# A change to a kernel

A Trainium2 kernel in Tile. Each change is traced through the code before it is run; then its result is given, and at the end why.

## The inputs

From the reference program:

~~~python
kernel_name = 'mk_xattn_ffn_d4_seqx_r8_c1eb67'
~~~

The reference program's inputs, by name, type and shape:

~~~text
x: float32 [4, 256, 256]
ctx_2048: float32 [4, 1601, 256]
pos_BxS2: int32 [4, 1601]
itok_BxS_4096_4607: int32 [4, 256]
L0_xattn_W_qkv: float32 [768, 256]
L0_xattn_W_o: float32 [256, 256]
L0_xattn_beta_q: float32 []
L0_xattn_beta_k: float32 []
L0_xattn_gate: float32 []
L0_xattn_log_tau: float32 []
L0_ffn_W1: float32 [8, 256, 512]
L0_ffn_b1: float32 [8, 512]
L0_ffn_W2: float32 [8, 512, 512]
L0_ffn_b2: float32 [8, 512]
L0_ffn_W3: float32 [8, 512, 256]
L0_ffn_b3: float32 [8, 256]
L0_ffn_Wg: float32 [256, 8]
L0_ffn_bg: float32 [8]
L1_xattn_Wq: float32 [2048, 256]
L1_xattn_Wk: float32 [512, 256]
L1_xattn_Wv: float32 [512, 256]
L1_xattn_Wo: float32 [256, 2048]
L1_xattn_q_norm_w: float32 [128]
L1_xattn_k_norm_w: float32 [128]
L1_ffn_weight: float32 [256, 256]
L1_ffn_scale_weight: float32 [256]
L1_ffn_bias: float32 [256]
L2_xattn_q_w: float32 [256, 256]
L2_xattn_q_b: float32 [256]
L2_xattn_k_w: float32 [256, 256]
L2_xattn_k_b: float32 [256]
L2_xattn_v_w: float32 [256, 256]
L2_xattn_v_b: float32 [256]
L2_xattn_k_img_w: float32 [256, 256]
L2_xattn_k_img_b: float32 [256]
L2_xattn_v_img_w: float32 [256, 256]
L2_xattn_v_img_b: float32 [256]
L2_xattn_o_w: float32 [256, 256]
L2_xattn_o_b: float32 [256]
L2_xattn_norm_q_w: float32 [256]
L2_xattn_norm_k_w: float32 [256]
L2_xattn_norm_k_img_w: float32 [256]
L2_ffn_Wg: float32 [256, 8]
L2_ffn_W1: float32 [8, 256, 352]
L2_ffn_W3: float32 [8, 256, 352]
L2_ffn_W2: float32 [8, 352, 256]
L2_ffn_sw1: float32 [256, 352]
L2_ffn_sw3: float32 [256, 352]
L2_ffn_sw2: float32 [352, 256]
L3_xattn_Wq: float32 [256, 2048]
L3_xattn_Wk: float32 [256, 512]
L3_xattn_Wv: float32 [256, 512]
L3_xattn_Wo: float32 [2048, 256]
L3_xattn_q_norm_w: float32 [128]
L3_xattn_k_norm_w: float32 [128]
L3_ffn_w_gate: float32 [256, 8]
L3_ffn_w_gate_up: float32 [8, 256, 256]
L3_ffn_w_down: float32 [8, 128, 256]
L3_ffn_w_sh_gate_up: float32 [256, 1024]
L3_ffn_w_sh_down: float32 [512, 256]
~~~

## The kernel

This version passes the check below. Parts that the changes do not touch are left out, as marked.

~~~python
import math
from contextlib import ExitStack, contextmanager
import concourse.bass as bass
import concourse.tile as tile
from concourse import mybir
from concourse._compat import with_exitstack
from concourse.masks import make_identity, make_upper_triangular
F32 = mybir.dt.float32
I32 = mybir.dt.int32
AF = mybir.ActivationFunctionType
ALU = mybir.AluOpType
AX = mybir.AxisListType
P = 128
B = 4
S = 256
D = 256
NC_ = 2
NJ = B * S // P
NCTX = 1601
IMG = 257
TXT = NCTX - IMG
E = 8
TOPK0 = 54
KVH, GRP, HD = 4, 4, 128
# ... lines 25 to 32 left out
LOWEST = -3.4e38
# ... lines 34 to 37 left out
PI2_B = 0.0019340515136718750
PI2_C = 2.0 * PI - PI2_A - PI2_B
def chunks(n):
    return [(o, min(P, n - o)) for o in range(0, n, P)]
@with_exitstack
def kernel_body(ctx: ExitStack, tc: tile.TileContext, A, out: bass.AP):
    nc = tc.nc
    pp = ctx.enter_context(tc.tile_pool(name="persist", bufs=1))
    sm = ctx.enter_context(tc.tile_pool(name="small", bufs=4))
    pools = {}
    def ps_tile(shape, tag):
        return pools["ps"].tile(shape, F32, tag=tag, name=tag, bufs=pools[tag])
    def ps_sc():
        return ps_tile([P, 2, 512], "sc")
    def ps_tr():
        return ps_tile([P, 512], "tr")
    def ps_acc():
        return ps_tile([P, 512], "acc")
# ... lines 56 to 63 stand in the diff
                    pools[k] = st.enter_context(
                        tc.tile_pool(name=k + "pool", bufs=bufs, space=getattr(bass.MemoryType, space))
                    )
            yield
    def wslot():
        return pools["w"].tile([P, 4096], F32, tag="w", name="w")
    turn = [0]
    def evac(o, i, engines="av"):
        e = engines[turn[0] % len(engines)]
        turn[0] += 1
        if e == "v":
            nc.vector.tensor_copy(o, i)
        else:
            nc.scalar.copy(o, i)
    X = []
    for j in range(NJ):
        xj = pp.tile([P, D], F32, tag=f"x{j}", name=f"x{j}")
        nc.sync.dma_start(xj, A["x"][j * P : (j + 1) * P, :])
        X.append(xj)
    ident = pp.tile([P, P], F32, tag="ident", name="ident")
    make_identity(nc, ident)
# ... lines 85 to 89 left out
    nc.sync.dma_start(cst, A["consts"])
    hmask, invf = cst[:, 0:8], cst[:, 8:72]
    def rsqrt(dst, src, mul, eps, n, k):
        t = small([P, E], "rsq_t")
        nc.vector.tensor_scalar(t[:n, :k], src, mul, eps, ALU.mult, ALU.add)
        nc.gpsimd.tensor_tensor(dst, t[:n, :k], mhalf[:n, :k], ALU.pow)
    def layernorm(nat=None):
        halves = []
        for hf in range(2):
            xt = pp.tile([P, NC_, 512], F32, tag="xlnT", name="xlnT", bufs=3)
            for pr in range(2):
                ps = ps_tr()
                pv = ps.rearrange("p (c t) -> p c t", c=NC_)
                for tt in range(2):
                    j = hf * 4 + pr * 2 + tt
                    st = small([P, 6], "bnst")
                    nc.vector.bn_stats(st, X[j])
                    mv = small([P, 2], "bnmv")
                    nc.vector.bn_aggr(mv, st)
                    rstd = small([P, 1], "rstd")
                    rsqrt(rstd, mv[:, 1:2], 1.0, 1e-5, P, 1)
                    xl = nat[j] if nat is not None else small([P, D], "xl", 2)
                    nc.vector.tensor_scalar(xl, X[j], mv[:, 0:1], rstd, ALU.subtract, ALU.mult)
                    for c in range(NC_):
                        nc.tensor.transpose(pv[:, c, tt * P : (tt + 1) * P], xl[:, c * P : (c + 1) * P], ident)
                evac(xt[:, :, pr * S : (pr + 1) * S], pv)
            halves.append(xt)
        return halves
    def xtok(xT, j, c):
        return xT[j // 4][:, c, (j % 4) * P : (j % 4 + 1) * P]
    def load_ctxT(b):
        t = pools["c"].tile([P, NC_, NCTX], F32, tag="ctxT", name="ctxT")
        nc.sync.dma_start(t, A["ctxT"][b])
        return t
    def residual(j, ps):
        nc.vector.tensor_tensor(X[j], ps, X[j], ALU.add)
    def bc(ap, n):
        return ap.unsqueeze(2).to_broadcast([P, NJ, n])
    def router(pool, xT, wg, bias=None):
        ps = ps_acc()
        pv = ps[:, 0 : NJ * E].rearrange("p (j e) -> p j e", e=E)
        for j in range(NJ):
            for c in range(NC_):
                nc.tensor.matmul(pv[:, j, :], xtok(xT, j, c), wg[:, c, :], start=(c == 0), stop=(c == NC_ - 1))
        lg = pool.tile([P, NJ, E], F32, tag="lg", name="lg")
        if bias is None:
            nc.vector.tensor_copy(lg, pv)
        else:
            nc.vector.tensor_tensor(lg, pv, bias.unsqueeze(1).to_broadcast([P, NJ, E]), ALU.add)
        mx = small([P, NJ], "rt_mx")
        nc.vector.tensor_reduce(mx, lg, AX.X, ALU.max)
        nc.vector.tensor_tensor(lg, lg, bc(mx, E), ALU.subtract)
        nc.scalar.activation(lg, lg, AF.Exp)
        s = small([P, NJ], "rt_s")
        nc.vector.tensor_reduce(s, lg, AX.X, ALU.add)
        nc.vector.reciprocal(s, s)
        pr = pool.tile([P, NJ, E], F32, tag="probs", name="probs")
        nc.vector.tensor_tensor(pr, lg, bc(s, E), ALU.mult)
        return pr
    def first_max(pool, p, tag):
        mx = small([P, NJ], tag + "_m")
        nc.vector.tensor_reduce(mx, p, AX.X, ALU.max)
        oh = pool.tile([P, NJ, E], F32, tag=tag, name=tag)
        nc.vector.tensor_tensor(oh, p, bc(mx, E), ALU.is_equal)
        nc.vector.tensor_tensor(oh, oh, revi.unsqueeze(1).to_broadcast([P, NJ, E]), ALU.mult)
        w = small([P, NJ], tag + "_w")
        nc.vector.tensor_reduce(w, oh, AX.X, ALU.max)
        nc.vector.tensor_tensor(oh, oh, bc(w, E), ALU.is_equal)
        return mx, oh
# ... lines 159 to 169 left out
    def topk_attention(xT):
        with (
            tc.tile_pool(name="l0a", bufs=2) as pool,
            tc.tile_pool(name="l0a1", bufs=1) as one,
        ):
            w = wslot()
            nc.sync.dma_start(w[:, 0:1024], A["l0a_w"])
            wq = w[:, 0:512].rearrange("p (c o) -> p c o", c=NC_)
            wo = w[:, 512:1024].rearrange("p (c o) -> p c o", c=NC_)
# ... lines 179 to 192 left out
            ch = chunks(NCTX)
            for b in range(B):
# ... lines 195 to 201 left out
                QT = pool.tile([P, NC_, S], F32, tag="QT", name="QT")
                ps = ps_acc()
                pv = ps.rearrange("p (c t) -> p c t", c=NC_)
# ... lines 205 to 212 left out
                PT = pool.tile([P, len(ch), S], F32, tag="PT", name="PT")
                rs = []
                for tt in range(2):
                    sc = pool.tile([P, NCTX], F32, tag="sc", name="sc")
                    for o in range(0, NCTX, 1024):
                        wd = min(1024, NCTX - o)
                        st = ps_sc()
# ... lines 220 to 226 left out
                        nc.scalar.copy(sc[:, o : o + wd], st.rearrange("p a b -> p (a b)")[:, :wd])
                    rounds = -(-TOPK0 // 8)
                    m8 = small([P, rounds, 8], "m8", 2)
                    work = pool.tile([P, NCTX], F32, tag="work", name="work")
                    src = sc
                    for r in range(rounds):
                        nc.vector.max(m8[:, r, :], src)
                        if r < rounds - 1:
                            nc.vector.match_replace(work, m8[:, r, :], src, LOWEST)
                            src = work
                    last = TOPK0 - 1
                    thr = m8[:, last // 8, last % 8 : last % 8 + 1]
                    nm = small([P, 1], "nm")
                    nc.vector.tensor_scalar_mul(nm, m8[:, 0, 0:1], -1.0)
                    pe = pool.tile([P, NCTX], F32, tag="pe", name="pe")
                    nc.scalar.activation(pe, sc, AF.Exp, bias=nm)
                    s = small([P, 1], "s0")
                    nc.vector.scalar_tensor_tensor(pe, sc, thr, pe, ALU.is_ge, ALU.mult, accum_out=s)
                    nc.vector.reciprocal(s, s)
                    rs.append(s)
                    transpose_rows(pe, ch, lambda c0, c1, n: PT[:n, c0:c1, tt * P : (tt + 1) * P], "a")
                OT = pool.tile([P, NC_, S], F32, tag="OT", name="OT")
                ps = ps_acc()
                pv = ps.rearrange("p (c t) -> p c t", c=NC_)
                for c in range(NC_):
                    for k, (o, n) in enumerate(ch):
                        nc.tensor.matmul(
                            pv[:, c, :], cn[:n, k, c * P : (c + 1) * P], PT[:n, k, :],
                            start=(k == 0), stop=(k == len(ch) - 1),
                        )
                nc.scalar.copy(OT, pv)
                for tt in range(2):
                    j = b * 2 + tt
                    ps = ps_acc()
                    for c in range(NC_):
                        nc.tensor.matmul(
                            ps[:, :D], OT[:, c, tt * P : (tt + 1) * P], wo[:, c, :],
                            start=(c == 0), stop=(c == NC_ - 1),
                        )
                    nc.vector.scalar_tensor_tensor(X[j], ps[:, :D], rs[tt], X[j], ALU.mult, ALU.add)
    def transpose_rows(src, ch, dst, engines):
        for c0 in range(0, len(ch), 4):
            group = ch[c0 : c0 + 4]
            ps = ps_tr()
            pv = ps.rearrange("p (c t) -> p c t", c=4)
            for i, (o, n) in enumerate(group):
                nc.tensor.transpose(pv[:n, i, :], src[:, o : o + n], ident)
            full = sum(n == P for _, n in group)
            if full:
                evac(dst(c0, c0 + full, P), pv[:, 0:full, :], engines)
            if full < len(group):
                n = group[-1][1]
                evac(dst(c0 + full, c0 + full + 1, n), pv[:n, full : full + 1, :], engines)
    def dense_moe(xT):
        with (
            tc.tile_pool(name="l0f", bufs=2) as pool,
            tc.tile_pool(name="l0f1", bufs=1) as one,
        ):
            wg = one.tile([P, NC_, E], F32, tag="wg", name="wg")
            nc.sync.dma_start(wg, A["l0f_wg"])
            bg = one.tile([P, E], F32, tag="bg", name="bg")
            nc.sync.dma_start(bg, A["l0f_bg"].partition_broadcast(P))
            b12 = one.tile([P, 2, E, 4], F32, tag="b12", name="b12")
            nc.sync.dma_start(b12, A["l0f_b12"])
            b3 = one.tile([P, E, D], F32, tag="b3", name="b3")
            nc.sync.dma_start(b3, A["l0f_b3"].partition_broadcast(P))
            probs = router(one, xT, wg, bg)
            _, _, comb = top2(one, probs)
            for e in range(E):
                w = wslot()
                nc.sync.dma_start(w, A["l0f_w"][e])
# ... lines 298 to 300 left out
                for hf in range(2):
                    h = xT[hf]
                    for layer, (wt, kc) in enumerate(((w1, 2), (w2, 4))):
                        nx = pool.tile([P, 4, 512], F32, tag=f"h{layer}", name=f"h{layer}")
                        for hc in range(4):
                            ps = ps_acc()
                            for k in range(kc):
                                nc.tensor.matmul(
                                    ps, wt[:, k, hc * P : (hc + 1) * P], h[:, k, :], start=(k == 0), stop=(k == kc - 1)
                                )
                            nc.scalar.activation(nx[:, hc, :], ps, AF.Gelu, bias=b12[:, layer, e, hc : hc + 1])
                        h = nx
                    for t in range(4):
                        j = hf * 4 + t
                        ps = ps_tr()
                        for k in range(4):
                            nc.tensor.matmul(
                                ps[:, :D], h[:, k, t * P : (t + 1) * P], w3[:, k, :], start=(k == 0), stop=(k == 3)
                            )
                        cw = comb[:, j, e : e + 1]
                        nc.vector.scalar_tensor_tensor(X[j], ps[:, :D], cw, X[j], ALU.mult, ALU.add)
# ... lines 322 to 353 stand in the diff
                    q = one.tile([P, m * 64], F32, tag="ang_q", name="ang_q")
                    nc.vector.tensor_tensor(
                        r.rearrange("p (c f) -> p c f", c=m),
                        pf[:, c0 : c0 + m].unsqueeze(2).to_broadcast([P, m, 64]),
                        invf.unsqueeze(1).to_broadcast([P, m, 64]), ALU.mult,
                    )
                    nc.vector.tensor_scalar(q, r, 1.0 / (2.0 * PI), MAGIC, ALU.mult, ALU.add)
                    nc.vector.tensor_scalar_add(q, q, -MAGIC)
                    for part in (PI2_A, PI2_B, PI2_C):
# ... lines 363 to 522 stand in the diff
            nc.sync.dma_start(w[:, 0:512], A["l1f_w"])
            wt = w[:, 0:512].rearrange("p (c o) -> p c o", c=NC_)
            sb = one.tile([P, 2, D], F32, tag="sb", name="sb")
            nc.sync.dma_start(sb, A["l1f_sb"].partition_broadcast(P))
            ws = one.tile([P, NC_, D], F32, tag="ws", name="ws")
            nc.vector.tensor_tensor(ws, wt, sb[:, 0, :].unsqueeze(1).to_broadcast([P, NC_, D]), ALU.mult)
            for j in range(NJ):
                ps = ps_acc()
                for c in range(NC_):
                    nc.tensor.matmul(ps[:, :D], xtok(xT, j, c), ws[:, c, :], start=(c == 0), stop=(c == NC_ - 1))
                nc.gpsimd.tensor_tensor(X[j], X[j], sb[:, 1, :], ALU.add)
                residual(j, ps[:, :D])
    def image_text(xT):
        ch = chunks(NCTX)
        nch = len(ch)
        mixed = TXT // P
        half = TXT - mixed * P
        G4 = NH2 // 4
        VW = HD2 + 1
        SEGS = [(0, 512), (512, 512), (1024, TXT - 1024), (TXT, IMG)]
        quads = [ch[i : i + 4] for i in range(0, nch, 4)]
        with (
            tc.tile_pool(name="l2a", bufs=2) as pool,
            tc.tile_pool(name="l2a1", bufs=1) as one,
        ):
            w = one.tile([P, 3072], F32, tag="w", name="w")
            nc.sync.dma_start(w, A["l2a_w"])
            wtx = w[:, 0:1024].rearrange("p (c o) -> p c o", c=NC_)
            wim = w[:, 1024:2048].rearrange("p (c o) -> p c o", c=NC_)
            wq = w[:, 2048:2560].rearrange("p (c o) -> p c o", c=NC_)
            wo = w[:, 2560:3072].rearrange("p (c o) -> p c o", c=NC_)
            nwk = one.tile([P, 3, D], F32, tag="nwk", name="nwk")
            for kind, lo, hi in ((0, 0, P), (1, 0, half), (1, half, P), (2, 0, P)):
                src = A["l2a_kvp"][1 if kind == 2 or lo else 0, 2 * D :]
                nc.sync.dma_start(nwk[lo:hi, kind, :], src.partition_broadcast(hi - lo))
            kvb = one.tile([2, 2 * D], F32, tag="kvb", name="kvb")
            nc.sync.dma_start(kvb, A["l2a_kvp"][:, 0 : 2 * D])
            flags = one.tile([2, 3, P], F32, tag="flags", name="flags")
            for kind, lo, hi, k in ((0, 0, P, 0), (1, 0, half, 0), (1, half, P, 1), (2, 0, P, 1)):
# ... lines 562 to 566 left out
            nc.sync.dma_start(qp, A["l2a_qp"].partition_broadcast(P))
            nc.vector.tensor_scalar_mul(qp[:, 1, :], qp[:, 1, :], HD2**-0.5)
            kpads = []
            for i, kind in enumerate((0, 0, 1, 2)):
                t = one.tile([P, NH2, 32], F32, tag=f"kpad{i}", name=f"kpad{i}")
                nc.gpsimd.memset(t, 0.0)
                for lo, hi, k in [[(0, P, 0)], [(0, half, 0), (half, P, 1)], [(0, P, 1)]][kind]:
                    nc.gpsimd.memset(t[lo:hi, :, HD2 + k : HD2 + k + 1], 1.0)
                kpads.append(t)
            qpads, vbufs = [], []
            for i in range(2):
                t = one.tile([P, 2, NH2, 32], F32, tag=f"qpad{i}", name=f"qpad{i}")
                nc.gpsimd.memset(t, 0.0)
                qpads.append(t)
                t = one.tile([P, nch + 1, NH2 * VW + 16], F32, tag=f"vbuf{i}", name=f"vbuf{i}")
                nc.gpsimd.memset(t, 1.0)
                nc.gpsimd.memset(t[half:, mixed, :], 0.0)
                nc.gpsimd.memset(t[:half, nch, :], 0.0)
                vbufs.append(t)
            state = {}
            def rms(src, n):
                sq = pool.tile([P, D], F32, tag="sq", name="sq", bufs=1)
                ss = small([P, 1], "ss1")
                nc.scalar.activation(sq[:n], src, AF.Square, accum_out=ss[:n])
                rs = small([P, 1], "rs1")
                rsqrt(rs[:n], ss[:n], 1.0 / D, 1e-6, n, 1)
                return rs
            def heads(ap):
                return ap.rearrange("p (h d) -> p h d", h=NH2)
            def produce(b):
                ctxT = load_ctxT(b)
                KT = pool.tile([P, G4, NCTX], F32, tag="KT", name="KT")
                V, Q = vbufs[b % 2], qpads[b % 2]
                QT = pool.tile([P, G4, S], F32, tag="QT0", name="QT0")
                state[b] = (KT, V, Q, QT)
                for tt in range(2):
                    ps = ps_tr()
                    for c in range(NC_):
                        nc.tensor.matmul(
                            ps[:, :D], xtok(xT, b * 2 + tt, c), wq[:, c, :], start=(c == 0), stop=(c == NC_ - 1)
                        )
                    kb = pool.tile([P, D], F32, tag="kb", name="kb")
                    nc.vector.tensor_tensor(kb, ps[:, :D], qp[:, 0, :], ALU.add)
                    rs = rms(kb, P)
                    nc.gpsimd.memset(Q[:, tt, :, HD2 : HD2 + 2], 0.0)
                    nc.vector.scalar_tensor_tensor(
                        Q[:, tt, :, 0:HD2], heads(kb), rs, heads(qp[:, 1, :]), ALU.mult, ALU.mult
                    )
                    yield
                    tr = ps_tr().rearrange("p (g t) -> p g t", g=G4)
# ... lines 617 to 621 left out
                for k, (o, n) in enumerate(ch):
# ... lines 623 to 632 left out
                    kv = pool.tile([P, 2 * D], F32, tag="kv", name="kv")
                    nc.scalar.copy(kv[:n], ps[:n])
                    rs = rms(kv[:n, 0:D], n)
# ... lines 636 to 643 left out
                    tr = ps_tr().rearrange("p (g t) -> p g t", g=G4)
# ... lines 645 to 649 left out
            def maxima(b, g):
                KT, _, Q, QT = state[b]
                for tt in range(2):
                    mx = small([P, 4, 3], "mx3")
# ... lines 654 to 671 left out
            def attend(b, g):
                KT, V, Q, _ = state[b]
                tr = ps_tr()
# ... lines 675 to 678 left out
                QT = pool.tile([P, S], F32, tag="QT1", name="QT1")
                evac(QT, tr[:, 0:S], "a")
                acc = ps_acc().rearrange("p (k t) -> p k t", k=2)
                if g == 0:
                    state["ob"] = pool.tile([P, 2, D], F32, tag="ob", name="ob", bufs=1)
                ob = state["ob"]
                began = set()
                def values(k0, pt):
                    for k in range(k0, min(k0 + 2, nch)):
                        n = ch[k][1]
                        kind = (k >= mixed) + (k > mixed)
                        for a, at in [[(0, k)], [(0, k), (1, nch)], [(1, k)]][kind]:
                            for j in range(4):
                                h = g * 4 + j
                                nc.tensor.matmul(
                                    acc[32 * j : 32 * j + 32, a, :], V[:n, at, h * VW : h * VW + 32], pt[:n, j, k - k0, :],
                                    start=(j not in began), stop=(k == nch - 1), skip_group_check=True,
                                )
                                began.add(j)
                waiting = None
                for k0 in range(0, nch, 2):
# ... lines 700 to 712 left out
                    if waiting is not None:
                        values(*waiting)
                    waiting = (k0, pt)
                values(*waiting)
# ... lines 717 to 719 left out
                tr = ps_tr()
# ... lines 721 to 736 left out
                for tt in range(2):
                    j = b * 2 + tt
                    tr = ps_tr()
# ... lines 740 to 754 left out
            ahead = iter(())
            for i, (b, g) in enumerate(slots):
                if g == 0:
                    ahead = produce(b + 1) if b + 1 < B else iter(())
# ... lines 759 to 761 left out
                nxt = maxima(*slots[i + 1]) if i + 1 < len(slots) else iter(())
# ... lines 763 to 770 left out
    def gated(pool, dst, psg, psu):
        g = pool.tile([P, 512], F32, tag="gate", name="gate")
        n, wd = dst.shape[0], math.prod(dst.shape[1:])
# ... lines 774 to 778 left out
    def capacity_moe(xT, nat):
        with (
            tc.tile_pool(name="l2f", bufs=2) as pool,
            tc.tile_pool(name="l2f1", bufs=1) as one,
        ):
# ... lines 784 to 797 left out
            slot = one.tile([P, CAP], F32, tag="slot", name="slot")
# ... lines 799 to 802 left out
            pv = ps[:, 0 : NJ * E].rearrange("p (j e) -> p j e", e=E)
# ... lines 804 to 827 left out
            for e in range(E):
# ... lines 829 to 844 left out
                ps = ps_tr()
                for hc, (o, n) in enumerate(H2C):
                    nc.tensor.matmul(ps[:, :D], hT[:n, hc, :], w2[:n, hc, :], start=(hc == 0), stop=(hc == 2))
                evac(oe[:, e, :], ps[:, :D])
            s1, s3, s2 = views(shw)
            for hf in range(2):
                hS = pool.tile([P, 3, 512], F32, tag="hS", name="hS")
                for hc, (o, n) in enumerate(H2C):
                    pg, pu = ps_acc(), ps_acc()
                    for ps, wt in ((pg, s1), (pu, s3)):
                        for c in range(NC_):
                            nc.tensor.matmul(
                                ps[:n, :], wt[:, c, o : o + n], xT[hf][:, c, :], start=(c == 0), stop=(c == NC_ - 1)
                            )
                    gated(pool, hS[:n, hc, :], pg[:n, :], pu[:n, :])
                for t in range(4):
                    ps = ps_tr()
                    for hc, (o, n) in enumerate(H2C):
# ... lines 863 to 865 left out
                    residual(hf * 4 + t, ps[:, :D])
            for j in range(NJ):
                sT = pool.tile([P, E, P], F32, tag="sT", name="sT")
                for k in range(2):
                    tr = ps_tr()
                    for i in range(4):
                        nc.tensor.transpose(tr[:, i * P : (i + 1) * P], seat[:, j, k * 4 + i, :], ident)
                    evac(sT[:, k * 4 : (k + 1) * 4, :].rearrange("p e t -> p (e t)"), tr)
                ps = ps_acc()
                for e in range(E):
                    nc.tensor.matmul(ps[:, :D], sT[:, e, :], oe[:, e, :], start=(e == 0), stop=(e == E - 1))
                nc.vector.scalar_tensor_tensor(X[j], ps[:, :D], gate[:, j : j + 1], X[j], ALU.mult, ALU.add)
    def shared_moe(xT):
        with (
            tc.tile_pool(name="l3f", bufs=2) as pool,
            tc.tile_pool(name="l3f1", bufs=1) as one,
        ):
            wg = one.tile([P, NC_, E], F32, tag="wg", name="wg")
            nc.sync.dma_start(wg, A["l3f_wg"])
            ws = []
            for k in range(2):
                w = wslot()
                nc.sync.dma_start(w[:, 0:3072].rearrange("p (e f) -> p e f", e=4), A["l3f_w"][:, k * 4 : (k + 1) * 4, :])
                ws += [w[:, i * 768 : (i + 1) * 768] for i in range(4)]
            shw = wslot()
            nc.sync.dma_start(shw[:, 0:3072], A["l3f_sw"])
            probs = router(one, xT, wg)
            m1, m2, comb = top2(one, probs)
            nc.vector.tensor_tensor(m1, m1, m2, ALU.add)
            nc.vector.reciprocal(m1, m1)
            nc.vector.tensor_tensor(comb, comb, bc(m1, E), ALU.mult)
            parts = []
            for e in range(E):
                gu = ws[e][:, 0:512].rearrange("p (c f) -> p c f", c=2)
                parts.append(([(gu[:, :, 0:I3], gu[:, :, I3:])], [ws[e][:, 512:768]], e))
            sgu = shw[:, 0:2048].rearrange("p (c f) -> p c f", c=2)
            parts.append((
# ... lines 903 to 906 left out
            for gus, downs, e in parts:
                for hf in range(2):
                    acts = pool.tile([P, len(gus), 512], F32, tag=f"act{len(gus)}", name="acts")
                    for i, (wgt, wup) in enumerate(gus):
                        pg, pu = ps_acc(), ps_acc()
                        for ps, wt in ((pg, wgt), (pu, wup)):
                            for c in range(NC_):
                                nc.tensor.matmul(ps, wt[:, c, :], xT[hf][:, c, :], start=(c == 0), stop=(c == NC_ - 1))
                        gated(pool, acts[:, i, :], pg, pu)
                    for t in range(4):
                        j = hf * 4 + t
                        ps = ps_tr()
                        for i, wd in enumerate(downs):
                            nc.tensor.matmul(
                                ps[:, :D], acts[:, i, t * P : (t + 1) * P], wd, start=(i == 0), stop=(i == len(downs) - 1)
                            )
                        if e is None:
                            residual(j, ps[:, :D])
                            nc.sync.dma_start(out[j * P : (j + 1) * P, :], X[j])
                        else:
                            nc.vector.scalar_tensor_tensor(
                                X[j], ps[:, :D], comb[:, j, e : e + 1], X[j], ALU.mult, ALU.add
                            )
# ... lines 930 to 936 stand in the diff
    with rings(3):
# ... lines 938 to 944 stand in the diff
    c = -(-k // P)
    if c * P != k:
        w = np.concatenate([w, np.zeros((c * P - k, n), w.dtype)])
    return w.reshape(c, P, n).transpose(1, 0, 2).reshape(P, c * n)
def _layout(np, a):
    cat = np.concatenate
    r = {"x": a["x"].reshape(B * S, D)}
    ctx = a["ctx_2048"]
    ctx = cat([ctx[:, IMG:], ctx[:, :IMG]], 1)
    r["ctx"] = ctx
    r["ctxT"] = ctx.reshape(B, NCTX, NC_, P).transpose(0, 3, 2, 1)
    pos = a["pos_BxS2"]
    pos = cat([a["itok_BxS_4096_4607"], pos[:, IMG:], pos[:, :IMG]], 1)
    n = -(-pos.shape[1] // P) * P
    pos = cat([pos, np.zeros((B, n - pos.shape[1]), pos.dtype)], 1)
    r["pos"] = pos.reshape(B, n // P, P).transpose(0, 2, 1)
    cst = np.zeros((P, 72), np.float32)
    cst[np.arange(P), np.arange(P) // HD2] = HD2**-0.5
    cst[:, 8:] = np.float32(1.0) / np.float32(THETA) ** (np.arange(0, HD, 2, dtype=np.float32) / np.float32(HD))
# ... lines 964 to 973 left out
    for key, name in (("l1a", "L1_xattn_"), ("l3a", "L3_xattn_")):
        g = lambda k: a[name + k]
        wq, wk, wv, wo = (g(k).T if key == "l1a" else g(k) for k in ("Wq", "Wk", "Wv", "Wo"))
        r[key + "_wq"] = _fold(np, wq)
        kv = np.stack([wk.reshape(D, KVH, HD), wv.reshape(D, KVH, HD)], 2)
        r[key + "_wkv"] = _fold(np, kv.reshape(D, KVH * 2 * HD))
        r[key + "_wo"] = _fold(np, wo)
        r[key + "_nw"] = np.stack([g("q_norm_w"), g("k_norm_w")])
# ... lines 982 to 1017 left out
~~~

## The check

Each version is built for the chip and then run in the instruction-level simulator with its race detector on. The run must end, and the outputs must be finite and agree with the reference within bounds. A version can fail by a data race, a semaphore race, a deadlock, NaN or inf, wrong values, a read of memory that it has not written, or a refusal by the build. The simulator fills memory that was never written with NaN and refuses most reads of bytes that still belong to an earlier tile. Tile gives a tile its slot at its first write; tiles of one tag take their slots in the order in which the code first writes them, while other ready work may be reordered; a deadlock over slots is found when the kernel is built.

## Change 1, to the kernel above

~~~diff
--- before.py
+++ after.py
@@ -56,8 +56,8 @@
     def small(shape, tag, bufs=4):
         return sm.tile(shape, F32, tag=tag, name=tag, bufs=bufs)
     @contextmanager
-    def rings(n, sc=2, tr=2, acc=2):
-        pools.update(sc=sc, tr=tr, acc=acc)
+    def rings(n, **banks):
+        pools.update(banks or dict(sc=2, tr=2, acc=2))
         with ExitStack() as st:
             for k, bufs, space in (("w", n, "SB"), ("c", 1, "SB"), ("ps", 2, bass.MemoryType.PSUM)):
                 if bufs:
@@ -322,32 +322,43 @@
                         nc.vector.scalar_tensor_tensor(X[j], b3[:, e, :], cw, X[j], ALU.mult, ALU.add)
     def gqa(xT, key, rope):
         ch = chunks(NCTX + (S if rope else 0))
-        nk, nch = ch[-1][0] + ch[-1][1], len(ch)
+        nch = len(ch)
         lead = S // P if rope else 0
+        W = nch * 32
+        lens = [sum(max(0, min(32, n - 32 * r)) for _, n in ch) for r in range(4)]
         with (
             tc.tile_pool(name=key, bufs=2) as pool,
             tc.tile_pool(name=key + "1", bufs=1) as one,
         ):
-            wqs, wos, wks = wslot(), wslot(), wslot()
-            nc.sync.dma_start(wqs, A[key + "_wq"])
-            nc.sync.dma_start(wks[:, 0:2048], A[key + "_wkv"])
-            nc.sync.dma_start(wos, A[key + "_wo"])
-            wq = wqs.rearrange("p (c o) -> p c o", c=NC_)
-            wkv = wks[:, 0:2048].rearrange("p (c h o) -> p c h o", c=NC_, h=KVH)
-            wo = wos.rearrange("p (h o) -> p h o", h=KVH * GRP)
             nw = one.tile([P, 2, HD], F32, tag="nw", name="nw")
             nc.sync.dma_start(nw, A[key + "_nw"].partition_broadcast(P))
             qw = one.tile([P, HD], F32, tag="qw", name="qw")
             nc.vector.tensor_scalar_mul(qw, nw[:, 0, :], HD**-0.5)
             kw = nw[:, 1, :]
+            if not rope:
+                nc.vector.tensor_tensor(qw, qw, kw, ALU.mult)
+            scs = []
+            for i in range(2):
+                t = ps_tile([P, 2, 512], f"sc{i}")
+                nc.vector.memset(t[64:P, :, lens[3] : W], LOWEST)
+                scs.append(t)
+            turn_sc = [0]
             state = {}
-            def angles(b):
+            def tables(b):
                 pi = one.tile([P, nch], I32, tag="pos_i", name="pos_i")
                 nc.sync.dma_start(pi, A["pos"][b])
                 pf = one.tile([P, nch], F32, tag="pos_f", name="pos_f")
                 nc.vector.tensor_copy(pf, pi)
-                cos = pool.tile([P, nch, 64], F32, tag="cos", name="cos", bufs=1)
-                sin = pool.tile([P, nch, 64], F32, tag="sin", name="sin", bufs=1)
+                cosw = one.tile([P, nch, HD], F32, tag="cosw", name="cosw")
+                sinw = one.tile([P, nch, HD], F32, tag="sinw", name="sinw")
+                cosq = one.tile([P, lead, HD], F32, tag="cosq", name="cosq")
+                sinq = one.tile([P, lead, HD], F32, tag="sinq", name="sinq")
+                def weigh(dst, src, w, sign, m):
+                    wb = w.unsqueeze(1).to_broadcast([P, m, 64])
+                    if sign > 0:
+                        nc.gpsimd.tensor_tensor(dst, src, wb, ALU.mult)
+                    else:
+                        nc.vector.scalar_tensor_tensor(dst, src, -1.0, wb, ALU.mult, ALU.mult)
                 for c0 in range(0, nch, 5):
                     m = min(5, nch - c0)
                     r = one.tile([P, m * 64], F32, tag="ang_r", name="ang_r")
@@ -363,160 +374,219 @@
                         nc.vector.scalar_tensor_tensor(r, q, -part, r, ALU.mult, ALU.add)
                     nc.vector.tensor_scalar(q, r, PI / 2, -2.0 * PI, ALU.is_gt, ALU.mult)
                     nc.vector.scalar_tensor_tensor(q, r, PI / 2, q, ALU.add, ALU.add)
-                    for v, dst in ((r, sin), (q, cos)):
+                    for v in (r, q):
                         nc.vector.tensor_scalar(v, v, PI_IN, -PI_IN, ALU.min, ALU.max)
-                        nc.scalar.activation(dst[:, c0 : c0 + m, :].rearrange("p c f -> p (c f)"), v, AF.Sin)
-                return cos, sin
-            def heads(src, n, m, wn, tab):
-                sq = pool.tile([P, 4, HD], F32, tag="sq", name="sq")
-                nc.scalar.activation(sq[:n, :m, :], src, AF.Square)
+                        nc.scalar.activation(v, v, AF.Sin)
+                    sin, cos = (v.rearrange("p (c f) -> p c f", c=m) for v in (r, q))
+                    for h in range(2):
+                        hs, other = slice(h * 64, h * 64 + 64), slice(64 - h * 64, 128 - h * 64)
+                        sign = 2 * h - 1
+                        weigh(cosw[:, c0 : c0 + m, hs], cos, kw[:, hs], 1, m)
+                        weigh(sinw[:, c0 : c0 + m, hs], sin, kw[:, other], sign, m)
+                        if c0 == 0:
+                            weigh(cosq[:, :, hs], cos[:, 0:lead], qw[:, hs], 1, lead)
+                            weigh(sinq[:, :, hs], sin[:, 0:lead], qw[:, other], sign, lead)
+                return cosw, sinw, cosq, sinq
+            def heads(src, n, m, tab, wn=None):
+                sq = pool.tile([P, HD], F32, tag="sq", name="sq")
                 ss = small([P, 4], "ss")
-                nc.vector.tensor_reduce(ss[:n, :m], sq[:n, :m, :], AX.X, ALU.add)
+                for i in range(m):
+                    nc.scalar.activation(sq[:n], src[:, i, :], AF.Square, accum_out=ss[:n, i : i + 1])
                 rs = small([P, 4], "rs")
                 rsqrt(rs[:n, :m], ss[:n, :m], 1.0 / HD, 1e-6, n, m)
                 nx = pool.tile([P, 4, HD], F32, tag="nx", name="nx")
                 for i in range(m):
-                    nc.vector.scalar_tensor_tensor(
-                        nx[:n, i, :], src[:, i, :], rs[:n, i : i + 1], wn[:n, :], ALU.mult, ALU.mult
-                    )
-                if not rope:
+                    if wn is not None:
+                        nc.vector.scalar_tensor_tensor(
+                            nx[:n, i, :], src[:, i, :], rs[:n, i : i + 1], wn[:n, :], ALU.mult, ALU.mult
+                        )
+                    else:
+                        nc.scalar.activation(nx[:n, i, :], src[:, i, :], AF.Copy, scale=rs[:n, i : i + 1])
+                if tab is None:
                     return nx
                 cos, sin = tab
-                t2 = pool.tile([P, 4, HD], F32, tag="sq", name="t2")
-                for half in range(2):
-                    nc.gpsimd.tensor_tensor(
-                        t2[:n, :m, half * 64 : half * 64 + 64], nx[:n, :m, 64 - half * 64 : 128 - half * 64],
-                        sin, ALU.mult,
-                    )
-                for half, op in ((0, ALU.subtract), (1, ALU.add)):
-                    hs = slice(half * 64, half * 64 + 64)
-                    nc.vector.tensor_tensor(nx[:n, :m, hs], nx[:n, :m, hs], cos, ALU.mult)
-                    nc.vector.tensor_tensor(nx[:n, :m, hs], nx[:n, :m, hs], t2[:n, :m, hs], op)
+                t2 = pool.tile([P, 4, HD], F32, tag="t2", name="t2", bufs=1)
+                for h in range(2):
+                    hs, other = slice(h * 64, h * 64 + 64), slice(64 - h * 64, 128 - h * 64)
+                    nc.gpsimd.tensor_tensor(t2[:n, :m, hs], nx[:n, :m, other], sin[:, :, hs], ALU.mult)
+                nc.vector.tensor_tensor(nx[:n, :m], nx[:n, :m], cos, ALU.mult)
+                nc.vector.tensor_tensor(nx[:n, :m], nx[:n, :m], t2[:n, :m], ALU.add)
                 return nx
             def produce(u):
                 b, kv = divmod(u, KVH)
+                w = pool.tile([P, 2560], F32, tag="w", name="w")
+                wq = w[:, 0:1024].rearrange("p (c o) -> p c o", c=NC_)
+                wkv = w[:, 1024:1536].rearrange("p (c o) -> p c o", c=NC_)
+                wo = w[:, 1536:2560].rearrange("p (h o) -> p h o", h=GRP)
+                nc.sync.dma_start(
+                    wkv, A[key + "_wkv"].rearrange("p (c h o) -> p c h o", c=NC_, h=KVH)[:, :, kv, :]
+                )
+                nc.sync.dma_start(
+                    wq, A[key + "_wq"].rearrange("p (c h o) -> p c h o", c=NC_, h=KVH)[:, :, kv, :]
+                )
+                nc.sync.dma_start(wo, A[key + "_wo"].rearrange("p (k h o) -> p k h o", k=KVH, h=GRP)[:, kv])
                 if kv == 0:
                     state["ctxT"] = load_ctxT(b)
                     if rope:
-                        state["tab"] = angles(b)
+                        state["tab"] = tables(b)
                 ctxT = state["ctxT"]
-                KT = pool.tile([P, nk], F32, tag="KT", name="KT")
+                KT = pool.tile([P, 4, W], F32, tag="KT", name="KT")
                 V = pool.tile([P, nch, HD], F32, tag="V", name="V")
                 QT = pool.tile([P, 2, GRP * P], F32, tag="QT", name="QT")
-                state[u] = (KT, V, QT)
+                state[u] = (KT, V, QT, wo)
                 for c0 in range(0, nch, 2):
                     group = ch[c0 : c0 + 2]
                     n, m = group[0][1], len(group)
                     if group[-1][1] != n:
                         raise ValueError("a part chunk beside a whole one")
-                    ps = ps_acc()
-                    pv = ps.rearrange("p (i o) -> p i o", i=2)
+                    pv = ps_tr().rearrange("p (i o) -> p i o", i=2)
                     for i, (o, _) in enumerate(group):
                         for c in range(NC_):
                             if c0 + i < lead:
                                 lhs = xtok(xT, b * 2 + c0 + i, c)
                             else:
                                 lhs = ctxT[:, c, o - lead * P : o - lead * P + n]
-                            nc.tensor.matmul(
-                                pv[:n, i, :], lhs, wkv[:, c, kv, :], start=(c == 0), stop=(c == NC_ - 1)
-                            )
+                            nc.tensor.matmul(pv[:n, i, :], lhs, wkv[:, c, :], start=(c == 0), stop=(c == NC_ - 1))
                     nc.scalar.copy(V[:n, c0 : c0 + m, :], pv[:n, :m, HD:])
-                    tab = tuple(t[:n, c0 : c0 + m, :] for t in state["tab"]) if rope else None
-                    kr = heads(pv[:n, :m, 0:HD], n, m, kw, tab)
+                    tab = tuple(t[:n, c0 : c0 + m, :] for t in state["tab"][0:2]) if rope else None
+                    kr = heads(pv[:n, :m, 0:HD], n, m, tab)
                     yield
                     tr = ps_tr()
                     for i in range(m):
                         nc.tensor.transpose(tr[:, i * P : i * P + n], kr[:n, i, :], ident[:n, :n])
-                    o = group[0][0]
-                    evac(KT[:, o : o + m * n], tr[:, 0 : m * n])
+                    if n == P:
+                        evac(
+                            KT[:, :, c0 * 32 : (c0 + m) * 32].rearrange("p r (k i) -> p k r i", k=m),
+                            tr[:, 0 : m * P].rearrange("p (k r i) -> p k r i", k=m, r=4),
+                        )
+                    else:
+                        for r in range(-(-n // 32)):
+                            k = min(32, n - 32 * r)
+                            evac(KT[:, r, c0 * 32 : c0 * 32 + k], tr[:, r * 32 : r * 32 + k])
                 for tt in range(2):
-                    ps = ps_acc()
+                    ps = ps_tr()
                     for c in range(NC_):
                         nc.tensor.matmul(
-                            ps, xtok(xT, b * 2 + tt, c), wq[:, c, kv * 512 : (kv + 1) * 512],
-                            start=(c == 0), stop=(c == NC_ - 1),
+                            ps, xtok(xT, b * 2 + tt, c), wq[:, c, :], start=(c == 0), stop=(c == NC_ - 1)
                         )
                     tab = None
                     if rope:
                         tab = tuple(
-                            t[:, tt, :].unsqueeze(1).to_broadcast([P, GRP, 64]) for t in state["tab"]
-                        )
-                    qr = heads(ps.rearrange("p (g o) -> p g o", g=GRP), P, GRP, qw, tab)
+                            t[:, tt, :].unsqueeze(1).to_broadcast([P, GRP, HD]) for t in state["tab"][2:4]
+                        )
+                    qr = heads(ps.rearrange("p (g o) -> p g o", g=GRP), P, GRP, tab, None if rope else qw)
                     yield
                     tr = ps_tr()
                     for g in range(GRP):
                         nc.tensor.transpose(tr[:, g * P : (g + 1) * P], qr[:, g, :], ident)
                     evac(QT[:, tt, :], tr)
-            def scores(u, tt, g):
-                KT, _, QT = state[u]
-                mx = small([P, 2], "mx")
-                tiles = []
-                for s, o in enumerate(range(0, nk, 1024)):
-                    wd = min(1024, nk - o)
-                    st = ps_sc()
-                    for k in range(0, wd, 512):
-                        n = min(512, wd - k)
-                        nc.tensor.matmul(
-                            st[:, k // 512, :n], QT[:, tt, g * P : (g + 1) * P], KT[:, o + k : o + k + n],
-                            start=True, stop=True,
-                        )
-                    flat = st.rearrange("p a b -> p (a b)")[:, :wd]
-                    nc.vector.tensor_reduce(mx[:, s : s + 1], flat, AX.X, ALU.max)
-                    tiles.append((o, wd, flat))
-                nm = small([P, 1], "nm")
-                nc.vector.tensor_reduce(nm, mx, AX.X, ALU.max, negate=True)
-                pe = pool.tile([P, nk], F32, tag="pe", name="pe")
-                sums = small([P, 2], "sums")
-                for s, (o, wd, flat) in enumerate(tiles):
-                    nc.scalar.activation(
-                        pe[:, o : o + wd], flat, AF.Exp, bias=nm, accum_out=sums[:, s : s + 1]
+            def scores(u, tt, pr):
+                KT, _, QT, _ = state[u]
+                ms = small([P, 2, 8], "ms")
+                pes = []
+                state[u, tt, pr] = (pes, ms)
+                for g in range(2):
+                    pe = pool.tile([P, 4, W], F32, tag="pe", name="pe", bufs=4)
+                    pes.append(pe)
+                    for a0 in range(0, 4, 2):
+                        st = scs[turn_sc[0] % 2]
+                        turn_sc[0] += 1
+                        for a in range(2):
+                            o = (pr * 2 + g) * P + (a0 + a) * 32
+                            for r in range(4):
+                                nc.tensor.matmul(
+                                    st[32 * r : 32 * r + 32, a, 0 : lens[r]], QT[:, tt, o : o + 32],
+                                    KT[:, r, 0 : lens[r]], start=True, stop=True,
+                                )
+                        at = g * 4 + a0
+                        nc.vector.tensor_reduce(ms[:, 0, at : at + 2], st[:, :, 0:W], AX.X, ALU.max, negate=True)
+                        for a in range(2):
+                            nc.scalar.activation(
+                                pe[:, a0 + a, :], st[:, a, 0:W], AF.Exp, bias=ms[:, 0, at + a : at + a + 1],
+                                accum_out=ms[:, 1, at + a : at + a + 1],
+                            )
+                        yield
+            def combine(u, tt, pr):
+                pes, ms = state[u, tt, pr]
+                tr = ps_tr()
+                for k in range(2):
+                    nc.tensor.transpose(tr[0:8, k * P : (k + 1) * P], ms[:, k, :], ident)
+                mt, st = (tr[0:8, k * P : (k + 1) * P].rearrange("p (r t) -> p r t", r=4) for k in range(2))
+                top = small([P, 32], "top", 2)[0:8]
+                nc.vector.tensor_reduce(top, mt.rearrange("p r t -> p t r"), AX.X, ALU.min)
+                f = small([P, 4, 32], "f", 2)[0:8]
+                nc.vector.tensor_tensor(f, top.unsqueeze(1).to_broadcast([8, 4, 32]), mt, ALU.subtract)
+                nc.scalar.activation(f, f, AF.Exp)
+                yield
+                fs = small([P, 4, 32], "fs", 2)[0:8]
+                nc.vector.tensor_tensor(fs, f, st, ALU.mult)
+                nc.vector.tensor_reduce(top, fs.rearrange("p r t -> p t r"), AX.X, ALU.add)
+                nc.vector.reciprocal(top, top)
+                nc.vector.tensor_tensor(f, f, top.unsqueeze(1).to_broadcast([8, 4, 32]), ALU.mult)
+                tr2 = ps_tr()
+                nc.tensor.transpose(tr2[:, 0:8], f.rearrange("p r t -> p (r t)"), ident[0:8, 0:8])
+                fac = small([P, 8], "fac", 2)
+                nc.vector.tensor_copy(fac, tr2[:, 0:8])
+                for g in range(2):
+                    for a in range(4):
+                        nc.gpsimd.tensor_scalar(
+                            pes[g][:, a, :], pes[g][:, a, :], fac[:, g * 4 + a : g * 4 + a + 1], 1.0, ALU.mult, ALU.mult
+                        )
+                yield
+                PT = pool.tile([P, nch, 2 * P], F32, tag="PT", name="PT")
+                state[u, tt, pr] = PT
+                for g in range(2):
+                    nc.vector.transpose(
+                        PT[:, :, g * P : (g + 1) * P].rearrange("p k (a t) -> p a k t", a=4),
+                        pes[g].rearrange("p a (k i) -> p a k i", k=nch),
                     )
-                rz = small([P, 1], "rz")
-                nc.vector.tensor_reduce(rz, sums, AX.X, ALU.add)
-                nc.vector.reciprocal(rz, rz)
-                nc.gpsimd.tensor_scalar(pe, pe, rz, 1.0, ALU.mult, ALU.mult)
-                return pe
-            def finish(u, tt, g, pe):
-                b, kv = divmod(u, KVH)
-                _, V, _ = state[u]
-                if g == 0:
-                    state["PT"] = one.tile([P, nch, GRP * P], F32, tag="PT", name="PT")
-                PT = state["PT"]
-                transpose_rows(pe, ch, lambda c0, c1, n: PT[:n, c0:c1, g * P : (g + 1) * P], "aav")
-                if g < GRP - 1:
-                    return
+                    yield
+            def values(u, tt, pr):
+                b, _ = divmod(u, KVH)
+                _, V, _, wo = state[u]
+                PT = state.pop((u, tt, pr))
                 ps = ps_acc()
                 for k, (o, n) in enumerate(ch):
-                    nc.tensor.matmul(ps, V[:n, k, :], PT[:n, k, :], start=(k == 0), stop=(k == nch - 1))
-                OT = pool.tile([P, GRP * P], F32, tag="OT", name="OT")
-                evac(OT, ps)
-                ps = ps_acc()
-                for i in range(GRP):
-                    nc.tensor.matmul(
-                        ps[:, :D], OT[:, i * P : (i + 1) * P], wo[:, kv * GRP + i, :],
-                        start=(i == 0), stop=(i == GRP - 1),
-                    )
-                residual(b * 2 + tt, ps[:, :D])
+                    nc.tensor.matmul(ps[:, 0 : 2 * P], V[:n, k, :], PT[:n, k, :], start=(k == 0), stop=(k == nch - 1))
+                    if k % 4 == 3 and k < 12:
+                        yield
+                if pr == 0:
+                    state["OT"] = pool.tile([P, GRP * P], F32, tag="OT", name="OT")
+                OT = state["OT"]
+                evac(OT[:, pr * 2 * P : (pr + 1) * 2 * P], ps[:, 0 : 2 * P])
+                if pr == 1:
+                    ps = ps_tr()
+                    for i in range(GRP):
+                        nc.tensor.matmul(
+                            ps[:, :D], OT[:, i * P : (i + 1) * P], wo[:, i, :], start=(i == 0), stop=(i == GRP - 1)
+                        )
+                    residual(b * 2 + tt, ps[:, :D])
+                    if tt == 1:
+                        del state[u]
+                yield
             units = B * KVH
             for _ in produce(0):
                 pass
-            steps = [(u, tt, g) for u in range(units) for tt in range(2) for g in range(GRP)]
-            ahead = iter(())
-            pe = scores(*steps[0])
-            for i, step in enumerate(steps):
-                if i % 8 == 0:
-                    ahead = produce(step[0] + 1) if step[0] + 1 < units else iter(())
-                next(ahead, None)
-                if i % 8 == 7:
+            steps = [(u, tt, pr) for u in range(units) for tt in range(2) for pr in range(2)]
+            none = iter(())
+            ahead = none
+            for _ in scores(*steps[0]):
+                pass
+            for i in range(len(steps) + 1):
+                if i < len(steps) and i % 4 == 0:
+                    ahead = produce(steps[i][0] + 1) if steps[i][0] + 1 < units else none
+                if i % 4 == 3:
                     for _ in ahead:
                         pass
-                nxt = scores(*steps[i + 1]) if i + 1 < len(steps) else None
-                if i % 8 < 5:
-                    next(ahead, None)
-                finish(*step, pe)
-                pe = nxt
-                if step[1:] == (1, GRP - 1):
-                    del state[step[0]]
+                sg = scores(*steps[i + 1]) if i + 1 < len(steps) else none
+                cg = combine(*steps[i]) if i < len(steps) else none
+                vg = values(*steps[i - 1]) if i > 0 else none
+                for q in range(4):
+                    for part in (sg, cg, vg, ahead):
+                        next(part, None)
+                for part in (sg, cg, vg):
+                    for _ in part:
+                        pass
     def linear(xT):
         with tc.tile_pool(name="l1f", bufs=1) as one:
             w = wslot()
@@ -930,7 +1000,9 @@
     with rings(3):
         topk_attention(layernorm())
         dense_moe(layernorm())
+    with rings(0, sc0=1, sc1=1, tr=3, acc=1):
         gqa(layernorm(), "l1a", rope=True)
+    with rings(1):
         linear(layernorm())
     with rings(0, sc=3, tr=1, acc=1):
         image_text(layernorm())
@@ -938,7 +1010,9 @@
         with tc.tile_pool(name="nat", bufs=1) as natp:
             nat = [natp.tile([P, D], F32, tag=f"nat{j}", name=f"nat{j}") for j in range(NJ)]
             capacity_moe(layernorm(nat), nat)
+    with rings(0, sc0=1, sc1=1, tr=3, acc=1):
         gqa(layernorm(), "l3a", rope=False)
+    with rings(3):
         shared_moe(layernorm())
 def _fold(np, w):
     k, n = w.shape
~~~

### Trace

**Step 1. The hunks in order.**
- `rings(n, **banks)`: `pools.update(banks or dict(sc=2, tr=2, acc=2))`; it changes only the PSUM tag counts.
- `gqa` head: `W`, `lens`; whole-layer weights in `wslot` go; two persistent PSUM tiles `sc0`, `sc1`, partly memset.
- `angles` becomes `tables`: `cosw`, `sinw`, `cosq`, `sinq`, in pool `one`.
- `heads`: `sq` shrinks, `accum_out` fills `ss`, `t2` gets its own tag.
- `produce`: per-unit weight tile `w` in `pool` (bufs=2), `KT` becomes `[P, 4, W]`, all PSUM work moves to tag `tr`.
- `scores`, `combine`, `values` are generators; tags `pe` (4), `PT` (2), `OT`, `ms`, `top`, `f`, `fs`, `fac`.
- The driver interleaves `sg, cg, vg, ahead` over four rounds per step.
- Calls: `rings(0, sc0=1, sc1=1, tr=3, acc=1)` around both `gqa` calls, `rings(1)` around `linear` and `rings(3)` around `shared_moe`.

**Step 2. PSUM banks.** `sc0` and `sc1` are `[P, 2, 512]` F32, two banks each; `tr=3` and `acc=1` are one bank each. 2+2+3+1 = 8, which fits. `linear` calls `wslot` once under `rings(1)`. `gqa` no longer calls it, so `rings(0, ...)` suffices there.

**Step 3. `lens` and the memset.** With rope, 1601+256 = 1857, giving 14 whole chunks and one of 65: `nch` 15, `W` 480, `lens` = 480, 480, 449, 448. The memset covers partitions 64 to 127, columns 448 to 479, in both banks. Matmul r=2 overwrites column 448 only; r=3 stops at 448. Are all 480 columns defined for `tensor_reduce`? Yes: rows 0 to 63 by matmul, the rest by matmul or LOWEST. Later `start=True` matmuls clear bits and not data, by the Trainium skill's PSUM page, so LOWEST survives. Exp of LOWEST plus the bias is 0. Without rope: `nch` 13, `W` 416, `lens` 416, 416, 385, 384, the same shape.

**Step 4. `KT` writes.** A whole group writes `KT[:, :, c0*32:(c0+m)*32]` viewed as `p k r i`, matching `tr` as `k r i`. The last group, c0=14, n=65, runs r=0,1,2 with k=32,32,1, filling 448:480, 448:480 and 448:449. That is exactly what `KT[:, r, 0 : lens[r]]` reads. No unwritten byte is met.

**Step 5. `combine` arithmetic and operands.** `ms[:, 0]` holds negated maxima and `ms[:, 1]` sums. Their transposes give `[8, 128]`, with column 32r+t. The minimum over r is minus the global maximum; `top - mt` is the row-group maximum minus the global one. Each `tensor_tensor` has one PSUM input, the other in SBUF. GpSimd touches only `pes` and `fac`, in SBUF. The block transpose takes partition 32r+t, column (a, k, i) to partition 32r+i, column (k, a, t): the key's place in chunk k, as `V[:n, k, :]` wants. The values come out right.

**Step 6. `pe` and `PT` slots.** In step i, `scores` of i+1 holds two `pe` tiles and `combine` of i holds two: four, the count. `PT` of i is written while `values` of i-1 reads the other: two. `acc` is used only by `values`, one at a time. These close.

**Step 7. `tr` slots taken alone.** Round 0: `combine` writes tile A and reads it again in round 1. `ahead` writes one transpose tile and one `pv`, each fully read within the same call. At `tr2` in round 1 the readers of A stand earlier. Three slots suffice if every producer can run. Do they all have their inputs?

**Step 8. The weight tile `w`.** `w = pool.tile([P, 2560], F32, tag="w", name="w")` lies in a pool of bufs=2. `produce(0)` is drained at the start: w(0). At i=0 `ahead = produce(1)`: w(1). At i=4, `steps[4]` is (1,0,0), so `ahead = produce(2)`: w(2), which needs the slot of w(0).

Who last reads w(0)? `state[u] = (KT, V, QT, wo)` keeps `wo` as a view of it. `values(*steps[i - 1])` at i=4 is `values(0, 1, 1)`, with pr == 1. It runs `wo[:, i, :]` matmuls. When? Its first three calls yield at k=3, 7, 11; the fourth call, in round q=3, does k=12 to 14, the evacuation and then `ps = ps_tr()` with the `wo` matmuls.

In round q=0 of the same step, `ahead` makes its first call: the DMA into `wkv` of w(2), then `pv_ = ps_tr()` written by matmuls with `wkv[:, c, :]`. (The name in the code is `pv`.) So w(2) is asked for before the last reader of w(0) appears in the code.

**Step 9. Can the scheduler reorder around it?** The late DMA alone would not be fatal, since other ready work may go ahead of it. The question is whether the `wo` matmul of unit 0 needs anything held behind w(2). It writes a tile of tag `tr`, and tiles of one tag are first written in the code's order. The `pv` tile of `produce(2)` precedes it in that tag. The chain is:
- `pv` of `produce(2)` first write needs `wkv` of w(2);
- w(2) needs the slot of w(0);
- w(0) is released only after the `wo` matmul of `values(0, 1, 1)`;
- that matmul first-writes a `tr` tile that comes after `pv` in the tag.

The cycle closes. Having three `tr` slots does not help, because the order of first writes holds it, not the number of slots. It does not depend on timing.

**Step 10. The neighbour `V`, for comparison.** V(2) is first written in round 0 at i=4 while `values(0, 1, 1)` still reads V(0) until round 3. Those matmuls go into `acc` and need only `PT`, finished at step 3. They can run ahead of the blocked `tr` tiles, so V alone makes no cycle. `KT` and `QT` of unit 0 are last read by `scores(0, 1, 1)` at i=2, earlier. Only `w` carries a late reader that itself needs a `tr` tile.

**Step 11. Space.** Pool `pool` with rope: 5120+3840+3840+2048+256+1024+512+7680+7680+1024 = 33024 words; `one` adds about 5406 words; together about 150 KiB. `ctxT` adds 12.5 KiB and the visible persistent tiles about 21 KiB. That leaves a margin well over 5 KiB below 208 KiB, with the small tags included. Some persistent tiles are in left-out lines.

**Step 12. Weighing.** Layout, arithmetic, banks and most slots hold. The finding of steps 8 and 9 is a cycle over `w` and `tr` at i=4 of the first `gqa` call, present on every schedule and due to be found when the kernel is built, before anything runs. The forecast is a deadlock.

Verdict before the run: it deadlocks (chance of passing: 7 in 100).

### Result

The version deadlocked.

~~~text
DeadlockException: Deadlock detected!
Tile pos_i_10012 (needed by I-10013, InstDMACopy from kernel.py::349) is waiting for a slot of tag 'pos_i' (without tag= or offset=, a tile's tag is its name) of pool 'l1a1' (bufs=1); all of that tag's slots are held by pos_i_7336.
Tile pos_f_7338 (needed by I-7339, InstTensorCopy from kernel.py::351) is waiting for a slot of tag 'pos_f' (without tag= or offset=, a tile's tag is its name) of pool 'l1a1' (bufs=1); all of that tag's slots are held by pos_f_4662.
Tile ang_r_4690 (needed by I-4692, InstTensorTensor from kernel.py::366) is waiting for a slot of tag 'ang_r' (without tag= or offset=, a tile's tag is its name) of pool 'l1a1' (bufs=1); all of that tag's slots are held by ang_r_4668.
Tile sinw_4665 (needed by I-4687, InstTensorTensor from kernel.py::359) is waiting for a slot of tag 'sinw' (without tag= or offset=, a tile's tag is its name) of pool 'l1a1' (bufs=1); all of that tag's slots are held by sinw_2321.
Tile sinq_4667 (needed by I-4689, InstTensorTensor from kernel.py::359) is waiting for a slot of tag 'sinq' (without tag= or offset=, a tile's tag is its name) of pool 'l1a1' (bufs=1); all of that tag's slots are held by sinq_2323.
Tile cosw_4664 (needed by I-4682, InstTensorTensor from kernel.py::359) is waiting for a slot of tag 'cosw' (without tag= or offset=, a tile's tag is its name) of pool 'l1a1' (bufs=1); all of that tag's slots are held by cosw_2320.
Tile cosq_4666 (needed by I-4684, InstTensorTensor from kernel.py::359) is waiting for a slot of tag 'cosq' (without tag= or offset=, a tile's tag is its name) of pool 'l1a1' (bufs=1); all of that tag's slots are held by cosq_2322.
Tile w_3350 (needed by I-3351, InstDMACopy from kernel.py::421) is waiting for a slot of tag 'w' (without tag= or offset=, a tile's tag is its name) of pool 'l1a' (bufs=2); all of that tag's slots are held by w_2310, w_2716.
[cut]
~~~

## Trying a fix

Steps 8 and 9 found this fault. `w_3350`, wanted by `I-3351` (`kernel.py::421`), is unit 2's weight tile; `w_2310` and `w_2716`, holding both slots, are those of units 0 and 1. The `tables` tiles listed wait further on; the message is cut after that line.

~~~diff
--- before.py
+++ after.py
@@ -582,4 +582,7 @@
                 cg = combine(*steps[i]) if i < len(steps) else none
                 vg = values(*steps[i - 1]) if i > 0 else none
+                if i % 4 == 0:
+                    for _ in vg:
+                        pass
                 for q in range(4):
                     for part in (sg, cg, vg, ahead):
~~~

At every unit boundary the old unit's `wo` matmuls and `V` reads now stand before the next `produce` starts, so their `tr` tile precedes its `pv`. Both `gqa` calls are covered. `PT` is complete a step earlier, and no slot count or space total changes. In the printed code every reused slot is then freed earlier in program order. The remaining risk is a fault the build hid: the `LOWEST` columns in PSUM, the block transpose, or values. Chance of passing: 77 in 100.

The patched version passed the check.

The pass confirms that the cycle is gone and that the build hid no second fault that the check finds; it was not run on a chip. The patch cures the fault but orders more than needed: at `i % 4 == 0` all of `values` also stands ahead of `scores` and `combine`, so the interleaving of `values` with the other three generators is given up at that step. Raising `w` to `bufs=3` would be another place, at 10 KiB per partition, untested.

## Why change 1 failed

The deciding rule stands with the check: tiles of one tag are first written in the order in which the code writes them. So the tile of the late `wo` product could not pass the prefetch's `pv`, however the rest was reordered. Of this cycle the printed part of the message shows the wait for `w`; the `tr` half is read from the code, and the pass of the patched version bears it out. Before the change, `gqa` loaded whole-layer weights once per call through `wslot()`; no unit rotated them, and no prefetch waited for a weight slot.

On a chip. The build stops while the instructions are being ordered, so no program exists and nothing reaches a chip.

The trace in hindsight. The forecast was right, and by the real cause. Steps 8 and 9 decided it: the third `w`, the round q=3 reader of `wo`, and the shared `tr` order.

Step 5 is false in "Each `tensor_tensor` has one PSUM input, the other in SBUF": `combine` has three, and the last, `f` times `top`, has both inputs in SBUF; two of three read PSUM.

Step 11's 33024 and 5406 words recount correctly; it leaned on left-out persistent tiles, and the patched version, with the same tiles, builds. Its pass also bears out steps 6 and 7, as the `pe`, `PT` and `tr` counts are unchanged. It does not test step 10: the patch puts the old unit's reads of `V` ahead of the next `produce` as well.

To carry over. When a tile moves into a rotating tag and a pipeline prefetches a later unit, find the last reader of each view of the old tile. If that reader needs a tile of a tag in which the prefetch's tile comes earlier in code order, and that earlier tile cannot be written before the new tile is, the slots can close a cycle.
